# A change to a kernel

A Trainium2 kernel in raw Bass. Each change is traced through the code before it is run; then its result is given, and at the end why.

## The inputs

The reference program's inputs, by name, type and shape:

~~~text
L0_attn_x: float32 [4, 1024, 128]
L0_attn_wq: float32 [1024, 128]
L0_attn_wk: float32 [1024, 128]
L0_attn_wv: float32 [1024, 128]
L0_attn_wo: float32 [128, 1024]
L0_ffn_lin0_w: float32 [128, 128]
L0_ffn_lin0_b: float32 [128]
L0_ffn_swi1_w1: float32 [128, 128]
L0_ffn_swi1_b1: float32 [128]
L0_ffn_swi1_w2: float32 [128, 128]
L0_ffn_swi1_b2: float32 [128]
L0_ffn_gate_w: float32 [8, 128]
L0_ffn_exp_w1: float32 [8, 128, 128]
L0_ffn_exp_w3: float32 [8, 128, 128]
L0_ffn_exp_w2: float32 [8, 128, 128]
L0_ffn_sh_w1: float32 [128, 256]
L0_ffn_sh_w3: float32 [128, 256]
L0_ffn_sh_w2: float32 [256, 128]
L0_ffn_lin1_w: float32 [128, 128]
L0_ffn_lin1_b: float32 [128]
L0_ffn_swi2_w1: float32 [128, 128]
L0_ffn_swi2_b1: float32 [128]
L0_ffn_swi2_w2: float32 [128, 128]
L0_ffn_swi2_b2: float32 [128]
~~~

## The kernel

This version passes the check below. Parts that the changes do not touch are left out, as marked.

~~~python
from contextlib import ExitStack
import numpy as np
import concourse.bass as bass
from concourse import mybir
F32 = mybir.dt.float32
F16 = mybir.dt.float16
BF16 = mybir.dt.bfloat16
ALU = mybir.AluOpType
ACT = mybir.ActivationFunctionType
AX = mybir.AxisListType
P = 128
B, T, D = 4, 1024, 128
HEADS, HD = 16, 64
HALF = HD // 2
GH = P // HALF
GROUPS = HEADS // GH
TT = T // P
NT = B * TT
CH = GH * HD // P
BANK = 512
SCALE = float(HD) ** -0.5
EPS = 1e-5
NEG = -1.0e30
MSCALE = 64.0
VW = 2 * HD + 2
E, TOPK, H = 8, 4, 128
SH = 2 * H
UNITS = [(j, max(j * P, half * BANK), (half + 1) * BANK - max(j * P, half * BANK))
         for half in range(T // BANK) for j in range((half + 1) * BANK // P)]
NU = len(UNITS)
SU = NU * GH
PAIR_END = {max(i for i, (j, c, w) in enumerate(UNITS) if j == 2 * q + 1 and c <= (2 * q + 1) * P < c + w): q
            for q in range(TT // 2)}
MAXP = [(t, c, min(BANK, (t + 1) * P - c)) for t in range(TT) for c in range(0, (t + 1) * P, BANK)]
LAG = 2
NP_ = 3
ROPE_LAG = 3
NAUX = 3
def plan(slots, near, far):
    at = {}
    def put(slot, step, item):
        at.setdefault((slot, step), []).append((slot,) + item)
    for s in slots:
        w = s >= 0
        if s > 0:
            for k, item in enumerate([("tr", 1, 0), ("tr", 1, 1), ("wo", 0), ("wo", 1)]):
                put(s, 3 + k, item)
        if s in far:
            for r in range(4):
                for half in range(2):
                    put(s, w * (1 + 10 * r + half), ("qk", r // 2, r % 2, half))
        if s in near:
            for tp in range(TT // 2):
                put(s, w * (11 + 10 * tp), ("v", tp))
            for h in range(GH):
                for k in range(len(MAXP)):
                    put(s, w * (8 + (h * len(MAXP) + k) * 3 // 4), ("mx", h, k))
            put(s, w * 44, ("mt",))
        if s >= 0:
            put(s, 2 * NU + 5, ("tr", 0, 0))
            put(s, 2 * NU + 7, ("tr", 0, 1))
    if slots[-1] == GROUPS - 1:
        for item in [("tr", 1, 0), ("tr", 1, 1), ("wo", 0), ("wo", 1)]:
            put(GROUPS, 4, item)
    steps = []
    number = {}
    for s in slots:
        for u in range(SU if s >= 0 else 1):
            steps.append((s, u))
    if slots[-1] == GROUPS - 1:
        steps += [(GROUPS, u) for u in range(5)]
    for key in steps:
        for item in at.get(key, []):
            number[item] = len(number)
    assert sum(len(v) for v in at.values()) == len(number)
    return steps, at, number
def lo_on_pool(u):
    return u % 3 == 0
class Box:
    pass
class Counts:
    def __init__(self):
        self.pool, self.dve = [], []
        p = d = 0
        for k in range(SU * GROUPS):
            if lo_on_pool(k % SU):
                p += 1
            else:
                d += 1
            self.pool.append(p)
            self.dve.append(d)
COUNTS = Counts()
def attention_block(nc, M, S, b, slots, near, far):
    steps, at, number = plan(slots, near, far)
    first = slots[0]
    def loads(s):
        return sum(x in near for x in slots if x <= s)
    def ropes(s):
        return sum(x in far for x in slots if x < s)
    def bank(item):
        return number[item] % NAUX
    def taken(eng, item):
        eng.wait_ge(S.aux_free[bank(item)], number[item] // NAUX + 1)
    def ready(eng, item):
        eng.wait_ge(S.aux_ready, number[item] + 1)
    def free(item):
        return S.aux_free[bank(item)]
    def parts(U):
        return U // SU, (U % SU) // NU, U % NU
    def wait_lo(eng, U):
        if lo_on_pool(U % SU):
            eng.wait_ge(S.lo_pool, COUNTS.pool[U])
        else:
            eng.wait_ge(S.lo_dve, COUNTS.dve[U])
    last_unit = SU * len(slots) - 1 if slots[0] >= 0 else -1
    def pairs_at(s, u):
        U = SU * s + u - LAG
        if s >= 0 and 0 <= U <= last_unit and U % NU in PAIR_END:
            return [(U, 4 * (U // NU) + PAIR_END[U % NU])]
        return []
    with nc.Block() as blk:
        @blk.tensor
        def _(pe):
            def scores(U):
                s, h, u = parts(U)
                j, c, w = UNITS[u]
                p = s % 2
                if u == 0 and h == 0 and s > 0:
                    pe.wait_ge(S.row_max_in, 16 * s)
                    pe.wait_ge(S.far_in, 32 * s)
                if U >= 2:
                    pe.wait_ge(S.exp_done, U - 1)
                diagonal = c == j * P
                out = M.psS[:, U % 2, 0:w]
                nc.tensor.matmul(out, M.K1[:, p, h, j * P:(j + 1) * P], M.Q1[:, p, h, c:c + w],
                                 start=True, stop=False)
                mm = nc.tensor.matmul(out, M.K2[0:HD + 1, p, h, j * P:(j + 1) * P],
                                      M.Q2[0:HD + 1, p, h, c:c + w], start=False, stop=not diagonal)
                if diagonal:
                    mm = nc.tensor.matmul(out[:, 0:P], M.ident16[:], M.maskT[:], start=False, stop=True)
                mm.then_inc(S.scores_ready, 1)
            def weighted(U):
                s, h, u = parts(U)
                j, c, w = UNITS[u]
                wait_lo(pe, U)
                for k in range(w // P):
                    t = c // P + k
                    n = 4 * (U // NU) + t // 2
                    first = j == 0 and t % 2 == 0
                    if first and n >= 3:
                        pe.wait_ge(S.out_added, n - 2)
                    O = M.psO[:, n % 3, 256 * (t % 2):256 * (t % 2) + 2 * HD + 1]
                    nc.tensor.matmul(O, M.Phi[:, U % NP_, k * P:(k + 1) * P], M.V[:, s % 2, j, h, 0:2 * HD + 1],
                                     start=first, stop=False, skip_group_check=True)
                    mm = nc.tensor.matmul(O[:, HD:2 * HD + 1], M.Plo[:, U % NP_, k * P:(k + 1) * P],
                                          M.V[:, s % 2, j, h, HD:2 * HD + 1],
                                          start=False, stop=j == t, skip_group_check=True)
                mm.then_inc(S.weighted_done, 1)
            def side(item):
                s, kind, *a = item
                X = M.psX[:, bank(item), :]
                g = (s + (2 if kind == "qk" else 1)) % GROUPS
                p = (s + 1) % 2
                if number[item] >= NAUX:
                    pe.wait_ge(S.aux_free[bank(item)], number[item] // NAUX)
                if kind == "qk":
                    which, n, half = a
                    if s == GROUPS - 2 and which == 0 and n == 0 and half == 0:
                        pe.wait_ge(S.xq_in, 16)
                    cols = (2 * g + half) * P
                    w = M.wkq[:, which]
                    for k, (wi, xi) in enumerate([(0, 0), (0, 1), (1, 0)]):
                        mm = nc.tensor.matmul(X, w[:, wi, cols:cols + P], M.xq[:, xi, n * BANK:(n + 1) * BANK],
                                              start=k == 0, stop=k == 2)
                elif kind == "v":
                    if s == GROUPS - 1 and a[0] == 0:
                        pe.wait_ge(S.xv_in, 16)
                    for k in range(2):
                        t = 2 * a[0] + k
                        for i, (wi, xi) in enumerate([(0, 0), (1, 0), (0, 1)]):
                            mm = nc.tensor.matmul(X[:, k * 256:(k + 1) * 256], M.xv[:, xi, t * P:(t + 1) * P],
                                                  M.wv[:, wi, g * 256:(g + 1) * 256],
                                                  start=i == 0, stop=i == 2)
                elif kind == "mx":
                    h, k = a
                    t, c, w = MAXP[k]
                    if k == 0 and h % 2 == 0:
                        pe.wait_ge(S.near_in[h // 2], 48 * loads(s))
                    diagonal = c + w == (t + 1) * P
                    mm = nc.tensor.matmul(X[:, 0:w], M.Q1[:, p, h, t * P:(t + 1) * P], M.K1[:, p, h, c:c + w],
                                          start=True, stop=not diagonal)
                    if diagonal:
                        mm = nc.tensor.matmul(X[:, w - P:w], M.ident16[:], M.maskN[:], start=False, stop=True)
                elif kind == "mt":
                    pe.wait_ge(S.row_max, loads(s))
                    mm = nc.tensor.transpose(X[0:GH * TT, 0:P], M.rmax[:], M.ident[:])
                elif kind == "tr":
                    c, half = a
                    own = s - 1 if c == 1 else s
                    if half == 0:
                        pe.wait_ge(S.out_scaled, 4 * (GH * own + 2 * (c + 1)))
                    for k in range(4):
                        mm = nc.tensor.transpose(X[:, k * P:(k + 1) * P],
                                                 M.On[:, 4 * half + k, c * P:(c + 1) * P], M.ident[:])
                elif kind == "wo":
                    half = a[0]
                    og = s - 1
                    taken(pe, (og, "tr", 0, half))
                    taken(pe, (s, "tr", 1, half))
                    for k in range(4):
                        for c in range(CH):
                            t = 4 * half + k
                            mm = nc.tensor.matmul(X[:, k * P:(k + 1) * P], M.OT[:, c, t * P:(t + 1) * P],
                                                  M.wo[:, CH * og + c, :], start=c == 0, stop=c == CH - 1)
                mm.then_inc(S.aux_ready, 1)
            for s, u in steps:
                U = SU * s + u
                if 0 <= U <= last_unit:
                    scores(U)
                for item in at.get((s, u), []) if s < GROUPS else []:
                    side(item)
                if s >= 0 and 0 <= U - LAG <= last_unit:
                    weighted(U - LAG)
                for item in at.get((s, u), []) if s == GROUPS else []:
                    side(item)
        @blk.scalar
        def _(act):
            def exps(U):
                w = UNITS[U % NU][2]
                act.wait_ge(S.scores_ready, U + 1)
                if U >= NP_:
                    wait_lo(act, U - NP_)
                    act.wait_ge(S.weighted_done, U - NP_ + 1)
                nc.scalar.activation(M.P32[:, U % NP_, 0:w], M.psS[:, U % 2, 0:w], ACT.Exp, scale=SCALE)
                nc.scalar.activation(M.Phi[:, U % NP_, 0:w], M.psS[:, U % 2, 0:w], ACT.Exp,
                                     scale=SCALE).then_inc(S.exp_done, 1)
            def side(item):
                s, kind, *a = item
                X = M.psX[:, bank(item), :]
                p = (s + 1) % 2
                if kind == "qk" and a[2] == 1:
                    which, n, _ = a
                    r = 4 * ropes(s) + 2 * which + n
                    act.wait_ge(S.rope_sum, r + 1)
                    if ropes(s) > 0 and n == 0:
                        act.wait_ge(S.q_out if which else S.k_out, 16 * GH * ropes(s))
                    nc.scalar.copy(M.HL[:, which, 0:2, n * BANK:(n + 1) * BANK], M.R[:]).then_inc(S.rope_hi, 1)
                elif kind == "v":
                    ready(act, item)
                    if s > 0 and a[0] == 0:
                        act.wait_ge(S.weighted_done, SU * s)
                    nc.scalar.copy(M.V[:, p, 2 * a[0]:2 * a[0] + 2, :, HD:2 * HD],
                                   X.rearrange("p (t h d) -> p t h d", t=2, h=GH)).then_inc(S.v_hi, 1)
                elif kind == "mt":
                    ready(act, item)
                    if s > 0:
                        act.wait_ge(S.row_max_in, 16 * s)
                    nc.scalar.activation(M.mrow[:], X[0:GH * TT, 0:P], ACT.Copy, scale=1.0 / MSCALE).then_inc(free(item), 1)
                elif kind == "tr":
                    ready(act, item)
                    og = s - 1 if a[0] == 0 else s - 2
                    if og >= 0:
                        ready(act, (og + 1, "wo", 1))
                    nc.scalar.copy(M.OT[:, a[0], a[1] * BANK:(a[1] + 1) * BANK], X).then_inc(free(item), 1)
            def out_lo(Uw, n):
                O = M.psO[:, n % 3, :].rearrange("p (t c) -> p t c", t=2)
                act.wait_ge(S.weighted_done, Uw + 1)
                if n >= 2:
                    act.wait_ge(S.out_added, n - 1)
                nc.scalar.copy(M.Olo[:, n % 2], O[:, :, 0:HD]).then_inc(S.out_lo, 1)
            for s, u in steps:
                U = SU * s + u
                if 0 <= U <= last_unit:
                    exps(U)
                if s == GROUPS:
                    for Uw, n in pairs_at(s, u):
                        out_lo(Uw, n)
                for item in at.get((s, u), []):
                    if s < 0 or item[1] != "qk":
                        side(item)
                for item in at.get((s, u - ROPE_LAG), []):
                    if s >= 0 and item[1] == "qk":
                        side(item)
                if s < GROUPS:
                    for Uw, n in pairs_at(s, u):
                        out_lo(Uw, n)
        @blk.vector
        def _(dve):
            def low(U):
                w = UNITS[U % NU][2]
                dve.wait_ge(S.exp_done, U + 1)
                nc.vector.tensor_tensor(M.Plo[:, U % NP_, 0:w], M.P32[:, U % NP_, 0:w], M.Phi[:, U % NP_, 0:w],
                                        ALU.subtract).then_inc(S.lo_dve, 1)
            def side(item):
                s, kind, *a = item
                X = M.psX[:, bank(item), :]
                p = (s + 1) % 2
                if kind == "qk":
                    which, n, half = a
                    r = 4 * ropes(s) + 2 * which + n
                    cols = slice(n * BANK, (n + 1) * BANK)
                    ready(dve, item)
                    if half == 0:
                        if r > 0:
                            dve.wait_ge(S.rope_sum, r)
                        nc.vector.tensor_tensor(M.R4[:, 0, :], X, M.cos[:, cols], ALU.mult)
                        nc.vector.tensor_tensor(M.R4[:, 2, :], X, M.sin[:, cols], ALU.mult).then_inc(free(item), 1)
                    else:
                        nc.vector.tensor_tensor(M.R4[:, 1, :], X, M.sin[:, cols], ALU.mult)
                        nc.vector.tensor_tensor(M.R4[:, 3, :], X, M.cos[:, cols], ALU.mult).then_inc(free(item), 1)
                elif kind == "v":
                    dve.wait_ge(S.v_hi, 4 * (loads(s) - 1) + a[0] + 1)
                    nc.vector.tensor_tensor(M.V[:, p, 2 * a[0]:2 * a[0] + 2, :, 0:HD],
                                            X.rearrange("p (t h d) -> p t h d", t=2, h=GH),
                                            M.V[:, p, 2 * a[0]:2 * a[0] + 2, :, HD:2 * HD],
                                            ALU.subtract).then_inc(free(item), 1)
                elif kind == "mx":
                    h, k = a
                    t, c, w = MAXP[k]
                    ready(dve, item)
                    nc.vector.tensor_reduce(M.pmax[:, int(c > 0), h, t:t + 1], X[:, 0:w], AX.X, ALU.max,
                                            negate=True).then_inc(free(item), 1)
                    if h == GH - 1 and k == len(MAXP) - 1:
                        taken(dve, item)
                        if s > 0:
                            ready(dve, (s - 1, "mt"))
                        nc.vector.tensor_tensor(M.rmax[:], M.pmax[:, 0].rearrange("p h t -> p (h t)"),
                                                M.pmax[:, 1].rearrange("p h t -> p (h t)"),
                                                ALU.min).then_inc(S.row_max, 1)
                elif kind == "wo":
                    ready(dve, item)
                    y = M.y[:, bass.ds(b * TT + 4 * a[0], 4), :].rearrange("p t d -> p (t d)")
                    if s == 1:
                        nc.vector.tensor_copy(y, X).then_inc(free(item), 1)
                    else:
                        taken(dve, (s - 1, "wo", a[0]))
                        nc.vector.tensor_tensor(y, X, y, ALU.add).then_inc(free(item), 1)
            def out_add(Uw, n):
                O = M.psO[:, n % 3, :].rearrange("p (t c) -> p t c", t=2)
                dve.wait_ge(S.out_lo, n + 1)
                if n >= 2:
                    dve.wait_ge(S.out_scaled, n - 1)
                nc.vector.reciprocal(M.rsum[:, n % 2, :, :], O[:, :, 2 * HD:2 * HD + 1])
                nc.vector.tensor_tensor(M.Osum[:, n % 2], O[:, :, HD:2 * HD], M.Olo[:, n % 2],
                                        ALU.add).then_inc(S.out_added, 1)
            for s, u in steps:
                U = SU * s + u
                if 0 <= U <= last_unit and not lo_on_pool(u):
                    low(U)
                if s == GROUPS:
                    for Uw, n in pairs_at(s, u):
                        out_add(Uw, n)
                for item in at.get((s, u), []):
                    side(item)
                if s < GROUPS:
                    for Uw, n in pairs_at(s, u):
                        out_add(Uw, n)
        @blk.gpsimd
        def _(pool):
            def low(U):
                w = UNITS[U % NU][2]
                pool.wait_ge(S.exp_done, U + 1)
                nc.gpsimd.tensor_tensor(M.Plo[:, U % NP_, 0:w], M.P32[:, U % NP_, 0:w], M.Phi[:, U % NP_, 0:w],
                                        ALU.subtract).then_inc(S.lo_pool, 1)
            def rotate(item, second):
                s, kind, *a = item
                if kind != "qk" or a[2] == 0:
                    return
                which, n, _ = a
                r = 4 * ropes(s) + 2 * which + n
                cols = slice(n * BANK, (n + 1) * BANK)
                if not second:
                    taken(pool, item)
                    if r > 0:
                        pool.wait_ge(S.rope_lo, r)
                    nc.gpsimd.tensor_tensor(M.R[:, 0, :], M.R4[:, 0, :], M.R4[:, 1, :], ALU.subtract)
                    nc.gpsimd.tensor_tensor(M.R[:, 1, :], M.R4[:, 2, :], M.R4[:, 3, :],
                                            ALU.add).then_inc(S.rope_sum, 1)
                    return
                pool.wait_ge(S.rope_hi, r + 1)
                nc.gpsimd.tensor_tensor(M.HL[:, which, 2:4, cols], M.R[:], M.HL[:, which, 0:2, cols],
                                        ALU.subtract).then_inc(S.rope_lo, 1)
            def out_scale(n):
                head = n // 4
                h, q = head % GH, n % 4
                pool.wait_ge(S.out_added, n + 1)
                own = head // GH
                if q == 0 and h % 2 == 0 and own > 0:
                    ready(pool, (own - 1, "tr", 0, 1) if h == 0 else (own, "tr", 1, 1))
                nc.gpsimd.tensor_tensor(M.On[:, 2 * q:2 * q + 2, h * HD:(h + 1) * HD], M.Osum[:, n % 2],
                                        M.rsum[:, n % 2].to_broadcast([P, 2, HD]),
                                        ALU.mult).then_inc(S.out_scaled, 1)
            for s, u in steps:
                U = SU * s + u
                if 0 <= U <= last_unit and lo_on_pool(u):
                    low(U)
                for item in at.get((s, u), []):
                    rotate(item, False)
                    if s < 0:
                        rotate(item, True)
                for item in at.get((s, u - ROPE_LAG - 1), []):
                    if s >= 0:
                        rotate(item, True)
                for _, n in pairs_at(s, u):
                    out_scale(n)
        @blk.sync
        def _(sp):
            def load(s):
                p = (s + 1) % 2
                if s > 0:
                    sp.wait_ge(S.scores_ready, SU * s)
                krows = M.k_way.rearrange("k f h n -> (k f) h n")
                qrows = M.q_way.rearrange("k f h n -> (k f) h n")
                if s > first:
                    sp.wait_ge(S.k_out, 16 * GH * ropes(s))
                    sp.wait_ge(S.q_out, 16 * GH * ropes(s))
                for i in range(2):
                    h = slice(2 * i, 2 * i + 2)
                    sp.dma_start(M.K1[:, p, h], krows[:, h]).then_inc(S.near_in[i], 16)
                    sp.dma_start(M.Q1[0:HD, p, h], qrows[0:HD, h]).then_inc(S.near_in[i], 16)
                    sp.dma_start(M.Q1[HD:P, p, h], qrows[0:HD, h]).then_inc(S.near_in[i], 16)
                sp.dma_start(M.K2[0:HD, p], krows[0:HD]).then_inc(S.far_in, 16)
                sp.dma_start(M.Q2[0:HD, p], qrows[HD:P]).then_inc(S.far_in, 16)
            def send(s, which):
                way, sent = (M.q_way, S.q_out) if which else (M.k_way, S.k_out)
                sp.wait_ge(S.rope_lo, 4 * ropes(s) + 2 * which + 2)
                if which == 0 and loads(s) > 0:
                    for i in range(2):
                        sp.wait_ge(S.near_in[i], 48 * loads(s))
                    sp.wait_ge(S.far_in, 32 * loads(s))
                for h in range(GH):
                    sp.dma_start(way[:, :, h, :].rearrange("k f n -> f k n"),
                                 M.HL[h * HALF:(h + 1) * HALF, which, :, :]).then_inc(sent, 16)
            for s in slots:
                if s in near:
                    load(s)
                    if s == GROUPS - 1:
                        ready(sp, (s - 1, "v", TT // 2 - 1))
                        sp.dma_start(M.xv[:], M.x_way[:, :, bass.ds((b + 1) * T, T)]).then_inc(S.xv_in, 16)
                if s in far:
                    if s == GROUPS - 2:
                        ready(sp, (s - 1, "qk", 1, 1, 1))
                        sp.dma_start(M.xq[:], M.x_way[:, :, bass.ds((b + 1) * T, T)]).then_inc(S.xq_in, 16)
                    send(s, 0)
                    send(s, 1)
                if s in near:
                    taken(sp, (s, "mt"))
                    sp.dma_start(M.Q2[HD:HD + 1, (s + 1) % 2, :, :].rearrange("o h (t i) -> o (h t) i", i=P),
                                 M.mrow[:]).then_inc(S.row_max_in, 16)
            if far:
                sp.wait_ge(S.k_out, 16 * GH * len(far))
                sp.wait_ge(S.q_out, 16 * GH * len(far))
            sp.wait_ge(S.far_in, 32 * len(near))
            sp.wait_ge(S.row_max_in, 16 * len(near))
def block_end(nc, S):
    nc.sync.sem_clear(range(S.first, S.last + 1))
    nc.all_engine_barrier()
def load_block(nc, I, M, S, stack, sb, ps):
    xs = sb(stack, "xs", [P, NT, D], F32)
    xn = sb(stack, "xn", [P, NT, D], F32)
    xT = sb(stack, "xT", [P, 2, NT * P], F16)
    w32 = sb(stack, "w32", [P, 3, HEADS * HD], F32)
    bn = sb(stack, "bn", [P, NT, 6], F32)
    mv = sb(stack, "mv", [P, NT, 2], F32)
    std = sb(stack, "std", [P, NT], F32)
    rstd = sb(stack, "rstd", [P, NT], F32)
    psT = ps(stack, "psT", [P, 2, BANK], F32)
    NB = NT * P // BANK
    x_tiles = I["x"].rearrange("b (t p) d -> p (b t) d", p=P)
    with nc.Block() as blk:
        @blk.sync
        def _(sp):
            for b in range(B):
                sp.dma_start(xs[:, b * TT:(b + 1) * TT, :], x_tiles[:, b * TT:(b + 1) * TT, :]).then_inc(S.x_load[b], 16)
            for k, w in enumerate((I["wk"], I["wq"], I["wv"])):
                sp.dma_start(w32[:, k, :], w).then_inc(S.w_in, 16)
            sp.dma_start(M.wo[:], I["wo"]).then_inc(S.c_in, 16)
            sp.dma_start(M.cos[:], I["cos"]).then_inc(S.c_in, 16)
            sp.dma_start(M.sin[:], I["sin"]).then_inc(S.c_in, 16)
            for k in range(NB):
                sp.wait_ge(S.split_lo, k + 1)
                cols = slice(k * BANK, (k + 1) * BANK)
                sp.dma_start(M.x_way[:, :, cols], xT[:, :, cols]).then_inc(S.stored, 16)
            sp.wait_ge(S.stored, 16 * NB)
            sp.wait_ge(S.c_in, 48)
        @blk.gpsimd
        def _(pool):
            nc.gpsimd.memset(M.ident[:], 0.0)
            nc.gpsimd.memset(M.ident16[:], 0.0)
            nc.gpsimd.memset(M.maskT[:], 0.0)
            nc.gpsimd.memset(M.maskN[:], 0.0).then_inc(S.consts, 1)
            pool.wait_ge(S.consts, 1)
            for t in (M.ident, M.ident16):
                nc.gpsimd.affine_select(out=t[:], in_=t[:], compare_op=ALU.not_equal, fill=1.0, base=0,
                                        pattern=[[-1, P]], channel_multiplier=1)
            nc.gpsimd.affine_select(out=M.maskT[:], in_=M.maskT[:], compare_op=ALU.is_ge, fill=NEG, base=0,
                                    pattern=[[1, P]], channel_multiplier=-1)
            nc.gpsimd.affine_select(out=M.maskN[:], in_=M.maskN[:], compare_op=ALU.is_ge, fill=NEG, base=0,
                                    pattern=[[-1, P]], channel_multiplier=1).then_inc(S.consts, 1)
        @blk.vector
        def _(dve):
            for b in range(B):
                dve.wait_ge(S.x_load[b], 16)
                for t in range(b * TT, (b + 1) * TT):
                    last = nc.vector.bn_stats(bn[:, t, :], xs[:, t, :])
            last.then_inc(S.stats, 1)
            dve.wait_ge(S.stats, 1)
            for t in range(NT):
                last = nc.vector.bn_aggr(mv[:, t, :], bn[:, t, :])
            last.then_inc(S.stats, 1)
            dve.wait_ge(S.stats, 2)
            nc.vector.tensor_scalar(std[:], mv[:, :, 1], EPS, None, ALU.add).then_inc(S.var_ready, 1)
            dve.wait_ge(S.std_ready, 1)
            nc.vector.reciprocal(rstd[:], std[:]).then_inc(S.stats, 1)
            dve.wait_ge(S.stats, 3)
            for t in range(NT):
                nc.vector.tensor_scalar(xn[:, t, :], xs[:, t, :], mv[:, t, 0:1], rstd[:, t:t + 1],
                                        ALU.subtract, ALU.mult).then_inc(S.norm_ready, 1)
            for k in range(NB):
                dve.wait_ge(S.split_hi, k + 1)
                cols = slice(k * BANK, (k + 1) * BANK)
                nc.vector.tensor_tensor(xT[:, 1, cols], psT[:, k % 2, :], xT[:, 0, cols],
                                        ALU.subtract).then_inc(S.split_lo, 1)
            for k, dst in enumerate((M.wkq[:, 0], M.wkq[:, 1], M.wv)):
                dve.wait_ge(S.split_hi, NB + k + 1)
                last = nc.vector.tensor_tensor(dst[:, 1, :], w32[:, k, :], dst[:, 0, :], ALU.subtract)
        @blk.scalar
        def _(act):
            act.wait_ge(S.var_ready, 1)
            nc.scalar.activation(std[:], std[:], ACT.Sqrt).then_inc(S.std_ready, 1)
            for k in range(NB):
                act.wait_ge(S.turned, k + 1)
                nc.scalar.copy(xT[:, 0, k * BANK:(k + 1) * BANK], psT[:, k % 2, :]).then_inc(S.split_hi, 1)
            act.wait_ge(S.w_in, 48)
            for k, dst in enumerate((M.wkq[:, 0], M.wkq[:, 1], M.wv)):
                nc.scalar.copy(dst[:, 0, :], w32[:, k, :]).then_inc(S.split_hi, 1)
        @blk.tensor
        def _(pe):
            pe.wait_ge(S.consts, 2)
            for k in range(NB):
                pe.wait_ge(S.norm_ready, 4 * k + 4)
                if k >= 2:
                    pe.wait_ge(S.split_lo, k - 1)
                for i in range(4):
                    mm = nc.tensor.transpose(psT[:, k % 2, i * P:(i + 1) * P], xn[:, 4 * k + i, :], M.ident[:])
                mm.then_inc(S.turned, 1)
    block_end(nc, S)
def init_block(nc, M, S):
    with nc.Block() as blk:
        @blk.vector
        def _(dve):
            nc.vector.memset(M.K2[HD:HD + 1], MSCALE)
            nc.vector.memset(M.V[:, :, :, :, 2 * HD:2 * HD + 1].rearrange("p a t h o -> p (a t h) o"), 1.0)
            nc.vector.memset(M.pmax[:], 3.0e38)
        @blk.sync
        def _(sp):
            sp.dma_start(M.xq[:], M.x_way[:, :, 0:T]).then_inc(S.xq_in, 16)
            sp.dma_start(M.xv[:], M.x_way[:, :, 0:T]).then_inc(S.xv_in, 16)
            sp.wait_ge(S.xq_in, 16)
            sp.wait_ge(S.xv_in, 16)
    block_end(nc, S)
def phase_attention(nc, I, M, S, sb, ps):
    with ExitStack() as stack:
        M.wkq = sb(stack, "wkq", [P, 2, 2, HEADS * HD], F16)
        M.wv = sb(stack, "wv", [P, 2, HEADS * HD], F16)
        M.wo = sb(stack, "wo", [P, HEADS * HD // P, D], F32)
        M.cos = sb(stack, "cos", [P, T], F32)
        M.sin = sb(stack, "sin", [P, T], F32)
        M.ident16 = sb(stack, "ident16", [P, P], BF16)
        M.maskT = sb(stack, "maskT", [P, P], BF16)
        M.maskN = sb(stack, "maskN", [P, P], BF16)
        with ExitStack() as temps:
            load_block(nc, I, M, S, temps, sb, ps)
        M.K1 = sb(stack, "K1", [P, 2, GH, T], F16)
        M.Q1 = sb(stack, "Q1", [P, 2, GH, T], F16)
        M.K2 = sb(stack, "K2", [P, 2, GH, T], F16)
        M.Q2 = sb(stack, "Q2", [P, 2, GH, T], F16)
        M.V = sb(stack, "V", [P, 2, TT, GH, VW], F16)
        M.P32 = sb(stack, "P32", [P, NP_, BANK], F32)
        M.Phi = sb(stack, "Phi", [P, NP_, BANK], F16)
        M.Plo = sb(stack, "Plo", [P, NP_, BANK], F16)
        M.R4 = sb(stack, "R4", [P, 4, BANK], F32)
        M.R = sb(stack, "R", [P, 2, BANK], F32)
        M.HL = sb(stack, "HL", [P, 2, 4, T], F16)
        M.On = sb(stack, "On", [P, TT, GH * HD], F32)
        M.OT = sb(stack, "OT", [P, CH, T], F32)
        M.Olo = sb(stack, "Olo", [P, 2, 2, HD], F32)
        M.Osum = sb(stack, "Osum", [P, 2, 2, HD], F32)
        M.rsum = sb(stack, "rsum", [P, 2, 2, 1], F32)
        M.pmax = sb(stack, "pmax", [P, 2, GH, TT], F32)
        M.rmax = sb(stack, "rmax", [P, GH * TT], F32)
        M.mrow = sb(stack, "mrow", [GH * TT, P], F16)
        M.xq = sb(stack, "xq", [P, 2, T], F16)
        M.xv = sb(stack, "xv", [P, 2, T], F16)
        M.psS = ps(stack, "psS", [P, 2, BANK], F32)
# ... lines 596 to 599 left out
        block_end(nc, S)
        slots = list(range(GROUPS))
        with nc.Fori(0, B - 1) as b:
            attention_block(nc, M, S, b, slots, slots, slots)
# ... lines 604 to 616 left out
        def _(sp):
            sp.dma_start(M.x1[:], x_tiles).then_inc(S.x_load[0], 16)
            for k, w in enumerate((I["lin0_w"], I["swi1_w1"], I["swi1_w2"], I["lin1_w"], I["swi2_w1"], I["swi2_w2"])):
                sp.dma_start(M.wd[:, k, :], w).then_inc(S.w_in, 16)
            for k, w in enumerate((I["lin0_b"], I["swi1_b1"], I["swi1_b2"], I["lin1_b"], I["swi2_b1"], I["swi2_b2"])):
                sp.dma_start(M.bias[:, k:k + 1], w.rearrange("(d o) -> d o", o=1)).then_inc(S.w_in, 16)
            sp.dma_start(M.gate[:], I["gate_w"]).then_inc(S.w_in, 16)
            sp.dma_start(M.w1[:, 0:E], I["exp_w1"].rearrange("e d h -> d e h")).then_inc(S.w_in, 16)
            sp.dma_start(M.w3[:, 0:E], I["exp_w3"].rearrange("e d h -> d e h")).then_inc(S.w_in, 16)
            sp.dma_start(M.w2[:, 0:E], I["exp_w2"].rearrange("e h d -> h e d")).then_inc(S.w_in, 16)
            sp.dma_start(M.w1[:, E:E + SH // H], I["sh_w1"].rearrange("d (c h) -> d c h", h=H)).then_inc(S.w_in, 16)
            sp.dma_start(M.w3[:, E:E + SH // H], I["sh_w3"].rearrange("d (c h) -> d c h", h=H)).then_inc(S.w_in, 16)
            sp.dma_start(M.w2[:, E:E + SH // H], I["sh_w2"].rearrange("(c h) d -> h c d", h=H)).then_inc(S.w_in, 16)
            sp.wait_ge(S.w_in, 16 * 19)
        @blk.vector
        def _(dve):
            for i, src in enumerate((M.y, M.x1)):
                for t in range(NT):
                    if i == 1:
                        dve.wait_ge(S.norm_ready, t + 1)
                    last = nc.vector.bn_stats(bn[:, i, t, :], src[:, t, :])
                last.then_inc(S.stats, 1)
                dve.wait_ge(S.stats, 3 * i + 1)
                for t in range(NT):
                    last = nc.vector.bn_aggr(mv[:, i, t, :], bn[:, i, t, :])
                last.then_inc(S.stats, 1)
                dve.wait_ge(S.stats, 3 * i + 2)
                nc.vector.tensor_scalar(std[:, i], mv[:, i, :, 1], EPS, None, ALU.add).then_inc(S.var_ready, 1)
                dve.wait_ge(S.std_ready, i + 1)
                nc.vector.reciprocal(rstd[:, i], std[:, i]).then_inc(S.stats, 1)
                dve.wait_ge(S.stats, 3 * i + 3)
                for t in range(NT):
                    nc.vector.tensor_scalar(zn[:, t, :], src[:, t, :], mv[:, i, t, 0:1], rstd[:, i, t:t + 1],
                                            ALU.subtract, ALU.mult).then_inc(S.step_a, 1)
            nc.vector.memset(M.tri[:], 1.0)
        @blk.scalar
        def _(act):
            for i in range(2):
                act.wait_ge(S.var_ready, i + 1)
                nc.scalar.activation(std[:, i], std[:, i], ACT.Sqrt).then_inc(S.std_ready, 1)
            for k in range(NT // 4):
                act.wait_ge(S.turned, k + 1)
                nc.scalar.copy(M.zT[:, k * BANK:(k + 1) * BANK], psT[:, k % 2, :]).then_inc(S.turned_out, 1)
        @blk.gpsimd
        def _(pool):
            pool.wait_ge(S.x_load[0], 16)
            for t in range(NT):
                pool.wait_ge(S.step_a, t + 1)
                nc.gpsimd.tensor_tensor(M.x1[:, t, :], M.x1[:, t, :], zn[:, t, :], ALU.add).then_inc(S.norm_ready, 1)
        @blk.tensor
        def _(pe):
            for k in range(NT // 4):
                pe.wait_ge(S.step_a, NT + 4 * k + 4)
                if k >= 2:
                    pe.wait_ge(S.turned_out, k - 1)
                for i in range(4):
                    mm = nc.tensor.transpose(psT[:, k % 2, i * P:(i + 1) * P], zn[:, 4 * k + i, :], M.ident[:])
                mm.then_inc(S.turned, 1)
    block_end(nc, S)
def front_block(nc, M, S, stack, sb, ps):
# ... lines 677 to 688 left out
    NB = NT * P // BANK
    TB = BANK // P
    with nc.Block() as blk:
        @blk.tensor
        def _(pe):
            for k in range(NB + 2):
                if k < NB:
                    if k >= 2:
                        pe.wait_ge(S.step_a, k - 1)
                    nc.tensor.matmul(psH[:, k % 2, :], M.wd[:, 0, :], M.zT[:, k * BANK:(k + 1) * BANK],
                                     start=True, stop=True).then_inc(S.step_b, 1)
                if 1 <= k <= NB:
                    i = k - 1
                    pe.wait_ge(S.step_a, i + 1)
                    if i >= 2:
                        pe.wait_ge(S.step_d, i - 1)
                    nc.tensor.matmul(psG[:, i % 2, :], M.wd[:, 1, :], h0[:, i % 2, :],
                                     start=True, stop=True).then_inc(S.step_c, 1)
                    nc.tensor.matmul(psU[:, i % 2, :], M.wd[:, 2, :], h0[:, i % 2, :],
                                     start=True, stop=True).then_inc(S.step_c, 1)
                if k >= 2:
                    i = k - 2
                    pe.wait_ge(S.step_d, i + 1)
                    for t in range(TB * i, TB * i + TB):
                        mm = nc.tensor.matmul(psL[:, t, :], M.h1T[:, t * P:(t + 1) * P], M.gate[:],
                                              start=True, stop=True)
                    mm.then_inc(S.step_e, 1)
        @blk.scalar
        def _(act):
            for k in range(NB):
                act.wait_ge(S.step_b, k + 1)
                if k >= 2:
                    act.wait_ge(S.step_c, 2 * k - 2)
                nc.scalar.activation(h0[:, k % 2, :], psH[:, k % 2, :], ACT.Identity,
                                     bias=M.bias[:, 0:1]).then_inc(S.step_a, 1)
                act.wait_ge(S.step_c, 2 * k + 1)
                if k >= 2:
                    act.wait_ge(S.step_d, k - 1)
                nc.scalar.activation(sg[:, k % 2, :], psG[:, k % 2, :], ACT.Silu,
                                     bias=M.bias[:, 1:2]).then_inc(S.step_f, 1)
            act.wait_ge(S.step_g, 2)
            nc.scalar.activation(score[:], logit[:], ACT.Exp).then_inc(S.step_h, 1)
        @blk.gpsimd
        def _(pool):
            nc.gpsimd.affine_select(out=M.tri[:], in_=M.tri[:], compare_op=ALU.is_ge, fill=0.0, base=-1,
                                    pattern=[[1, E], [-1, E]], channel_multiplier=0).then_inc(S.consts, 1)
        @blk.vector
        def _(dve):
            for k in range(NB):
                dve.wait_ge(S.step_f, k + 1)
                dve.wait_ge(S.step_c, 2 * k + 2)
                nc.vector.scalar_tensor_tensor(out=M.h1T[:, k * BANK:(k + 1) * BANK], in0=psU[:, k % 2, :],
                                               scalar=M.bias[:, 2:3], in1=sg[:, k % 2, :],
                                               op0=ALU.add, op1=ALU.mult).then_inc(S.step_d, 1)
            done = [0]
            dve.wait_ge(S.step_e, NB)
            def then(ins):
                done[0] += 1
                ins.then_inc(S.step_g, 1)
                dve.wait_ge(S.step_g, done[0])
            def wide(ap):
                return ap.to_broadcast([P, NT, E])
            then(nc.vector.tensor_reduce(small[:, 0, :, 0], psL[:], AX.X, ALU.max))
            then(nc.vector.tensor_tensor(logit[:], psL[:], wide(small[:, 0]), ALU.subtract))
            dve.wait_ge(S.step_h, 1)
            then(nc.vector.tensor_reduce(small[:, 1, :, 0], score[:], AX.X, ALU.add))
            then(nc.vector.reciprocal(small[:, 2], small[:, 1]))
            then(nc.vector.tensor_tensor(score[:], score[:], wide(small[:, 2]), ALU.mult))
            own = score[:].unsqueeze(3).to_broadcast([P, NT, E, E])
            other = score[:].unsqueeze(2).to_broadcast([P, NT, E, E])
            dve.wait_ge(S.consts, 1)
            nc.vector.tensor_tensor(same[:], other, own, ALU.is_equal)
            then(nc.vector.tensor_tensor(more[:], other, own, ALU.is_gt))
            then(nc.vector.tensor_tensor(same[:], same[:], M.tri[:].unsqueeze(1).to_broadcast([P, NT, E, E]),
                                         ALU.mult))
            then(nc.vector.tensor_tensor(more[:], more[:], same[:], ALU.add))
            then(nc.vector.tensor_reduce(rank[:], more[:], AX.X, ALU.add))
            then(nc.vector.tensor_scalar(rank[:], rank[:], TOPK - 0.5, None, ALU.is_lt))
            then(nc.vector.tensor_tensor(rank[:], rank[:], score[:], ALU.mult))
            then(nc.vector.tensor_reduce(small[:, 3, :, 0], rank[:], AX.X, ALU.add))
            then(nc.vector.reciprocal(small[:, 0], small[:, 3]))
            then(nc.vector.tensor_tensor(M.comb[:], rank[:], wide(small[:, 0]), ALU.mult))
    block_end(nc, S)
def expert_block(nc, M, S, R, i):
    TB = BANK // P
    NC = SH // H
    work = [(k, c) for k in range(2) for c in [*range(E, E + NC), *range(E)]]
    W = len(work)
    with nc.Block() as blk:
        @blk.tensor
        def _(pe):
            def hidden(n):
                k, c = work[n]
                if n >= 2:
                    pe.wait_ge(S.step_b, n - 1)
                x = M.h1T[:, bass.ds((2 * i + k) * BANK, BANK)]
                nc.tensor.matmul(R.psG[:, n % 2, :], M.w1[:, c, :], x, start=True, stop=True).then_inc(S.step_a, 1)
                nc.tensor.matmul(R.psU[:, n % 2, :], M.w3[:, c, :], x, start=True, stop=True).then_inc(S.step_a, 1)
            def back(n):
                k, c = work[n]
                if c == E:
                    return
                chunks = range(n - NC + 1, n + 1) if c > E else [n]
                o = n - k * (NC - 1) - (NC - 1)
                pe.wait_ge(S.step_b, n + 1)
                if o >= 2:
                    pe.wait_ge(S.step_c, o - 1)
                for t in range(TB):
                    for m in chunks:
                        mm = nc.tensor.matmul(R.psY[:, o % 2, t * P:(t + 1) * P], R.hid[:, m % 4, t * P:(t + 1) * P],
                                              M.w2[:, work[m][1], :], start=m == chunks[0], stop=m == n)
                mm.then_inc(S.step_d, 1)
            for n in range(W + 1):
                if n < W:
                    hidden(n)
                if n >= 1:
                    back(n - 1)
        @blk.scalar
        def _(act):
            for n in range(W):
                act.wait_ge(S.step_a, 2 * n + 1)
                if n >= 2:
                    act.wait_ge(S.step_b, n - 1)
                nc.scalar.activation(R.sg[:, n % 2, :], R.psG[:, n % 2, :], ACT.Silu).then_inc(S.step_e, 1)
        @blk.vector
        def _(dve):
            def gated(n):
                dve.wait_ge(S.step_e, n + 1)
                dve.wait_ge(S.step_a, 2 * n + 2)
                o = n - 4 - (n - 4) // (E + NC) * (NC - 1) - (NC - 1)
                if n >= 4:
                    dve.wait_ge(S.step_d, max(o, 0) + 1)
                nc.vector.tensor_tensor(R.hid[:, n % 4, :], R.psU[:, n % 2, :], R.sg[:, n % 2, :],
                                        ALU.mult).then_inc(S.step_b, 1)
            def add(n):
                k, c = work[n]
                if c == E:
                    return
                o = n - k * (NC - 1) - (NC - 1)
                dve.wait_ge(S.step_d, o + 1)
                at = (2 * i + k) * TB
                if c > E:
                    nc.vector.tensor_copy(M.moe[:, bass.ds(at, TB), :].rearrange("p t d -> p (t d)"),
                                          R.psY[:, o % 2, :]).then_inc(S.step_c, 1)
                    return
                dve.wait_ge(S.step_c, o)
                for t in range(TB):
                    acc = M.moe[:, bass.ds(at + t, 1), :].rearrange("p t d -> p (t d)")
                    last = nc.vector.scalar_tensor_tensor(
                        out=acc, in0=R.psY[:, o % 2, t * P:(t + 1) * P],
                        scalar=R.comb[:, k * TB + t, c:c + 1], in1=acc, op0=ALU.mult, op1=ALU.add)
                last.then_inc(S.step_c, 1)
            nc.vector.tensor_copy(R.comb[:].rearrange("p t e -> p (t e)"),
                                  M.comb[:, bass.ds(2 * i * TB, 2 * TB), :].rearrange("p t e -> p (t e)"))
            for n in range(W + 1):
                if n < W:
                    gated(n)
                if n >= 1:
                    add(n - 1)
    block_end(nc, S)
def back_block(nc, M, S, stack, sb, ps, out):
# ... lines 850 to 863 left out
    NB = NT * P // BANK
    TB = BANK // P
# ... lines 866 to 868 left out
        def _(pe):
            for k in range(NB + 3):
                if k < NB:
                    if k >= 2:
                        pe.wait_ge(S.step_b, k - 1)
                    for t in range(TB):
                        mm = nc.tensor.transpose(psM[:, k % 2, t * P:(t + 1) * P], M.moe[:, TB * k + t, :], M.ident[:])
                    mm.then_inc(S.step_a, 1)
                if 1 <= k <= NB:
                    i = k - 1
                    pe.wait_ge(S.step_b, i + 1)
                    if i >= 1:
                        pe.wait_ge(S.step_d, i)
                    nc.tensor.matmul(psH[:], M.wd[:, 3, :], mT[:, i % 2, :], start=True, stop=True).then_inc(S.step_c, 1)
                if 2 <= k <= NB + 1:
                    i = k - 2
                    pe.wait_ge(S.step_d, i + 1)
                    if i >= 2:
                        pe.wait_ge(S.step_g, i - 1)
                    nc.tensor.matmul(psG[:, i % 2, :], M.wd[:, 4, :], h3[:, i % 2, :],
                                     start=True, stop=True).then_inc(S.step_e, 1)
                    nc.tensor.matmul(psU[:, i % 2, :], M.wd[:, 5, :], h3[:, i % 2, :],
                                     start=True, stop=True).then_inc(S.step_e, 1)
                if k >= 3:
                    i = k - 3
                    pe.wait_ge(S.step_g, i + 1)
                    if i >= 1:
                        pe.wait_ge(S.norm_ready, i)
                    for t in range(TB):
                        mm = nc.tensor.transpose(psN[:, t * P:(t + 1) * P], h4[:, i % 2, t * P:(t + 1) * P], M.ident[:])
                    mm.then_inc(S.step_h, 1)
        @blk.scalar
        def _(act):
            for k in range(NB + 2):
                if k < NB:
                    act.wait_ge(S.step_a, k + 1)
                    if k >= 2:
                        act.wait_ge(S.step_c, k - 1)
                    nc.scalar.copy(mT[:, k % 2, :], psM[:, k % 2, :]).then_inc(S.step_b, 1)
                if 1 <= k <= NB:
                    i = k - 1
                    act.wait_ge(S.step_c, i + 1)
                    if i >= 2:
                        act.wait_ge(S.step_e, 2 * i - 2)
                    nc.scalar.activation(h3[:, i % 2, :], psH[:], ACT.Identity,
                                         bias=M.bias[:, 3:4]).then_inc(S.step_d, 1)
                if k >= 2:
                    i = k - 2
                    act.wait_ge(S.step_e, 2 * i + 1)
                    if i >= 2:
                        act.wait_ge(S.step_g, i - 1)
                    nc.scalar.activation(sg[:, i % 2, :], psG[:, i % 2, :], ACT.Silu,
                                         bias=M.bias[:, 4:5]).then_inc(S.step_f, 1)
            act.wait_ge(S.var_ready, 1)
            nc.scalar.activation(std[:], std[:], ACT.Sqrt).then_inc(S.std_ready, 1)
        @blk.vector
        def _(dve):
            for k in range(NB + 1):
                if k < NB:
                    dve.wait_ge(S.step_f, k + 1)
                    dve.wait_ge(S.step_e, 2 * k + 2)
                    if k >= 2:
                        dve.wait_ge(S.step_h, k - 1)
                    nc.vector.scalar_tensor_tensor(out=h4[:, k % 2, :], in0=psU[:, k % 2, :],
                                                   scalar=M.bias[:, 5:6], in1=sg[:, k % 2, :],
                                                   op0=ALU.add, op1=ALU.mult).then_inc(S.step_g, 1)
                if k >= 1:
                    i = k - 1
                    dve.wait_ge(S.step_h, i + 1)
                    for t in range(TB):
                        nc.vector.bn_stats(bn[:, TB * i + t, :], psN[:, t * P:(t + 1) * P])
                    nc.vector.tensor_copy(hn[:, TB * i:TB * i + TB, :].rearrange("p t d -> p (t d)"),
                                          psN[:]).then_inc(S.norm_ready, 1)
            dve.wait_ge(S.norm_ready, NB)
            for t in range(NT):
                last = nc.vector.bn_aggr(mv[:, t, :], bn[:, t, :])
            last.then_inc(S.stats, 1)
            dve.wait_ge(S.stats, 1)
            nc.vector.tensor_scalar(std[:], mv[:, :, 1], EPS, None, ALU.add).then_inc(S.var_ready, 1)
            dve.wait_ge(S.std_ready, 1)
            nc.vector.reciprocal(rstd[:], std[:]).then_inc(S.stats, 1)
            dve.wait_ge(S.stats, 2)
            for t in range(NT):
                nc.vector.tensor_scalar(hn[:, t, :], hn[:, t, :], mv[:, t, 0:1], rstd[:, t:t + 1],
                                        ALU.subtract, ALU.mult).then_inc(S.split_hi, 1)
        @blk.gpsimd
        def _(pool):
            for t in range(NT):
                pool.wait_ge(S.split_hi, t + 1)
                nc.gpsimd.tensor_tensor(M.x1[:, t, :], M.x1[:, t, :], hn[:, t, :], ALU.add).then_inc(S.split_lo, 1)
        @blk.sync
        def _(sp):
            for k in range(NB):
                sp.wait_ge(S.split_lo, TB * (k + 1))
                sp.dma_start(out_tiles[:, TB * k:TB * k + TB, :], M.x1[:, TB * k:TB * k + TB, :]).then_inc(S.stored, 16)
            sp.wait_ge(S.stored, 16 * NB)
def phase_ffn(nc, I, M, S, sb, ps, out):
    with ExitStack() as stack:
# ... lines 967 to 982 left out
        with ExitStack() as temps:
            R = Box()
# ... lines 985 to 994 left out
def build(nc, I, out):
    with ExitStack() as top:
        numbers = []
        def sem(name):
            x = top.enter_context(nc.semaphore(name))
            numbers.append(x.num)
            return x
        def sb(stack, name, shape, dt):
            return stack.enter_context(nc.sbuf_tensor(name, shape, dt))
        def ps(stack, name, shape, dt):
            return stack.enter_context(nc.psum_tensor(name, shape, dt))
        S = Box()
# ... lines 1007 to 1050 left out
        M = Box()
        M.ident = sb(top, "ident", [P, P], F32)
        M.y = sb(top, "y", [P, NT, D], F32)
        M.x_way = nc.dram_tensor("x_way", (P, 2, NT * P), F16, kind="Internal").ap()
        M.k_way = nc.dram_tensor("k_way", (4, HALF, GH, T), F16, kind="Internal").ap()
        M.q_way = nc.dram_tensor("q_way", (4, HALF, GH, T), F16, kind="Internal").ap()
        phase_attention(nc, I, M, S, sb, ps)
        phase_ffn(nc, I, M, S, sb, ps, out)
def rotary_table():
    inv = np.float32(1.0) / np.float32(10000.0) ** (np.arange(0, HD, 2, dtype=np.float32) / np.float32(HD))
    angle = np.outer(np.arange(T, dtype=np.float32), inv.astype(np.float32)).astype(np.float32)
    cos, sin = np.cos(angle).astype(np.float32), np.sin(angle).astype(np.float32)
    return (np.ascontiguousarray(np.tile(cos.T, (GH, 1))), np.ascontiguousarray(np.tile(sin.T, (GH, 1))))
def by_halves(w):
    w = w.reshape(GROUPS, GH, 2, HALF, D).transpose(4, 0, 2, 1, 3)
    return np.ascontiguousarray(w.reshape(D, HEADS * HD))
def kernel(**inputs):
    import concourse.bacc as bacc
    from concourse.bass_utils import run_bass_kernel_spmd
    a = {name.removeprefix("L0_ffn_").removeprefix("L0_attn_"): np.asarray(v) for name, v in inputs.items()
         if name != "L0_attn_x"}
    laid = {name: np.ascontiguousarray(v) for name, v in a.items() if name not in ("wq", "wk", "wv", "wo", "gate_w")}
    laid["x"] = np.ascontiguousarray(np.asarray(inputs["L0_attn_x"]))
    laid["wq"], laid["wk"] = by_halves(a["wq"]), by_halves(a["wk"])
# ... lines 1075 to 1079 left out
    I = {name: nc.dram_tensor(f"in_{name}", v.shape, mybir.dt.from_np(v.dtype), kind="ExternalInput").ap()
         for name, v in laid.items()}
    out = nc.dram_tensor("out", (B, T, D), F32, kind="ExternalOutput").ap()
# ... lines 1083 to 1086 left out
~~~

## The check

Each version is built for the chip and then run in the instruction-level simulator with its race detector on. The run must end, and the outputs must be finite and agree with the reference within bounds. A version can fail by a data race, a semaphore race, a deadlock, NaN or inf, wrong values, a read of memory that it has not written, or a refusal by the build. The simulator fills memory that was never written with NaN and refuses most reads of bytes that still belong to an earlier tile. The race detector takes semaphore waits and drains, with what follows from them, as order. Queue order serves between TensorE's matmuls and transposes, except in the row-tile case below; on another engine it does not order a compute instruction's write after an earlier compute instruction's read, whatever the distance. It also counts as data races, when nothing orders them, two engines on one PSUM bank and 32-partition quadrant, reads included; two matmuls from different row tiles of one tiling mode into one bank and quadrant; and two Pool instructions in which different Q7 cores both read or both write the same 16 partitions, the cores being counted from each operand's start partition. A wait on an engine's compute instruction covers its earlier compute instructions. Most reads of SBUF or PSUM bytes last written under another tensor's name are refused, padding included.

## Change 1, to the kernel above

~~~diff
--- before.py
+++ after.py
@@ -32,8 +32,8 @@
 PAIR_END = {max(i for i, (j, c, w) in enumerate(UNITS) if j == 2 * q + 1 and c <= (2 * q + 1) * P < c + w): q
             for q in range(TT // 2)}
 MAXP = [(t, c, min(BANK, (t + 1) * P - c)) for t in range(TT) for c in range(0, (t + 1) * P, BANK)]
-LAG = 2
-NP_ = 3
+LAG = 4
+NP_ = 6
 ROPE_LAG = 3
 NAUX = 3
 def plan(slots, near, far):
~~~

### Trace

1. The diff has one hunk with two constants.
- `LAG` 2→4 moves `weighted(U - LAG)` on PE. It also moves `pairs_at`, which places `out_lo` on ACT, `out_add` on DVE and `out_scale` on Pool.
- `NP_` 3→6 widens the rings of `P32`, `Phi` and `Plo`, and changes the waits in `exps`. Semaphores concerned: `exp_done`, `lo_pool`, `lo_dve`, `weighted_done`, `out_lo`, `out_added`, `out_scaled`.

2. Constants: `HALF`=32, `GH`=4, `GROUPS`=4, `CH`=2. `UNITS` holds j=0..3 for half 0 and j=0..7 for half 1, so `NU`=12 and `SU`=48. `PAIR_END` = {1:0, 3:1, 9:2, 11:3}, so the last pair of each head ends on its last unit.

3. Does the wider ring fit? Bytes per partition:
- ident 512 and y 16384 give 16896.
- wkq 8192, wv, wo, cos, sin 16384, three 256-byte constants 768: 42240.
- K1, Q1, K2, Q2 65536: 107776. V 16640: 124416.
- P32 12288, Phi 6144, Plo 6144: 148992.
- R4 8192, R 4096, HL 16384, On 8192, OT 8192: 194048.
- Olo, Osum 2048; rsum, pmax, rmax, mrow 656; xq, xv 8192: 204944.
The Trainium skill's SBUF page gives about 208 KiB usable, 212992 bytes. About 8 KB remains, so it fits.

4. Is a ring slot reused too early? At U=6, slot 0, `exps` runs `wait_lo(act, U - NP_)` for low(0) and `act.wait_ge(S.weighted_done, U - NP_ + 1)`, value 1, for weighted(0). The low pass reads P32, and weighted reads Phi and Plo. At U=47, slot 5, the same waits name unit 41. `low(U)` overwrites Plo only after `exp_done` U+1, which follows ACT's wait on `weighted_done`. Those lines order every reuse.

5. Does the exp wait stall PE in slot 0? weighted(0) is issued at step 4, and exps(6) needs it; scores(6) comes at step 6. In general weighted(U-6) is issued at step U-2, before scores(U). No cycle.

6. Is a psO slot reclaimed safely? weighted(4) starts pairs 2 and 3 at step 8. Pair 3 waits `out_added` 1, which comes from pair 0, ended at unit 1 and handled at step 5. weighted(12), at step 16, starts pairs 4 and 5 with waits of 2 and 3. Pair 2 ended at unit 9, handled at step 13. The distances between weighted and its readers keep their order.

7. Do the mid-slot transposes have their inputs? `put(s, 2 * NU + 5, ("tr", 0, 0))` is step 29. In slot 0 it waits `out_scaled` 8, which is pair 7, ended at unit 23. PE issues weighted(23) at step 27, so the transpose comes later in PE's stream.

8. What of the first-chunk transposes of the next slot? `put(s, 3 + k, item)` places `("tr", 1, 0)` at step 3 of slot s. For s=1, own=0 and c=1, so `pe.wait_ge(S.out_scaled, 4 * (GH * own + 2 * (c + 1)))` asks for 16. The sixteenth increment is out_scale(15). That waits `out_added` 16, whose add waits `out_lo` 16, whose copy waits `weighted_done` 48, the increment of weighted(47).

9. When is weighted(47) issued? U-LAG=47 gives U=51, which is slot 1, u=3. Within a step below `GROUPS`, PE runs `scores(U)`, then `side(item)`, then `weighted(U - LAG)`. At (1,3), PE has issued weighted up to 46 (at (1,2)), issues scores(51), then stops in the side wait. weighted(47) sits behind that wait in PE's own queue. Before the change, U-2=47 fell at u=1, two steps ahead of it.

10. Could another increment supply the sixteenth? `out_scaled` is raised only once per pair in `out_scale`, and pair 15 is tied by `pairs_at` to Uw=47. The waits for `out_lo` and `weighted_done` have exact counts, so 15 is the most that can be reached. PE's sequencer does not pass a waiting instruction to reach a later matmul; the skill's reordering covers only LDWEIGHTS pull-ahead. The cycle therefore holds on every schedule.

11. Remaining places. In the tail, `steps += [(GROUPS, u) for u in range(5)]` gives weighted(188..191) at u=0..3, and the side items at u=4 come after. `v` in slot s>0 at step 11 waits `weighted_done` 48s, issued at step 3. Neither is a fault. The prologue call is left out; its slots are not guessed, and the loop call has `slots = list(range(GROUPS))`, which contains slot 1.

12. Weighing: space fits, and the ring and psO reuses are closed by their waits. The one fault is certain: PE at slot 1, step 3 waits for `out_scaled` 16, which depends on weighted(47) queued after it. The forecast is that all engines come to rest there in the first attention iteration, a deadlock.

Verdict before the run: it deadlocks (chance of passing: 2 in 100).

### Result

The version deadlocked.

~~~text
DeadlockException: Deadlock detected!
simulate(): machine quiescent with 31 timeline(s) still parked — deadlock:
  core 0 I-1672: parked on SemWait { wait: SyncWait { sync_type: semaphore, id: 107, ant_name: Some("out_scaled"), wait_mode: sem_ge_imm, wait_value: Some(16), wait_reg: None }, receive_overhead_ns: 29 }
  core 0 I-4299: parked on SemWait { wait: SyncWait { sync_type: semaphore, id: 108, ant_name: Some("aux_ready"), wait_mode: sem_ge_imm, wait_value: Some(66), wait_reg: None }, receive_overhead_ns: 8 }
  core 0 I-5520: parked on SemWait { wait: SyncWait { sync_type: semaphore, id: 105, ant_name: Some("out_lo"), wait_mode: sem_ge_imm, wait_value: Some(16), wait_reg: None }, receive_overhead_ns: 11 }
  core 0 I-6435: parked on SemWait { wait: SyncWait { sync_type: semaphore, id: 106, ant_
~~~

## Trying a fix

Steps 8 to 10 found it: I-1672 is PE's `out_scaled` 16. ACT also blocks: I-4299, `aux_ready` 66, is item 65, that transpose (63 items in slot 0, two `qk`), ahead of the `out_lo` copy that I-5520 awaits. The item must move past step 3 on both engines.

~~~diff
--- before.py
+++ after.py
@@ -45,5 +45,5 @@
         if s > 0:
             for k, item in enumerate([("tr", 1, 0), ("tr", 1, 1), ("wo", 0), ("wo", 1)]):
-                put(s, 3 + k, item)
+                put(s, LAG + k, item)
         if s in far:
             for r in range(4):
~~~

The four items move to steps 4 to 7. At step 3 PE issues weighted(47), ACT runs `out_lo` for pair 15, and DVE and Pool finish it, all before the transpose at step 4. The `qk` items at steps 1 and 2 and the `mx` items from step 8 keep the numbering and the psX banks unchanged. The tail already stands at step 4. The remaining risk is a fault hidden later or in the left-out calls; the printed ring waits make that unlikely. Chance of passing: 92 in 100.

The patched version passed the check.

The pass confirms that moving the four items to steps 4 to 7 ends the deadlock and that `LAG = 4` with `NP_ = 6` fits and runs (the patched version was not run on a chip). The patch cures the fault and keeps both constants. A `LAG` of 6 would need further mends: `2 * NU + 5` and `range(5)` stay fixed.

## Why change 1 failed

An engine runs its queue in order, and a wait in it holds back the work behind it. Before the change, `LAG = 2` put unit 47 and its `out_lo`, `out_add` and `out_scale` at step 1, ahead of the transpose at step 3. A chip would hang too: the same waits can never be met, and the Trainium skill's page on debugging hangs names unsatisfiable waits as a usual cause.

The trace in hindsight. Steps 8 to 10 decided it and hold: the wait, the pair and PE's order of side before weighted are as the code has them.

The account was incomplete in one place. Step 8 tied `out_lo` only to `weighted_done` 48 and did not see that ACT's own transpose copy also stands ahead of `out_lo` in step 3. So step 12's "The one fault" names only PE's part: issuing `weighted` before `side` on PE alone would have left ACT blocked.

The patched version keeps `NP_ = 6` and passed, so its run also bears out step 3's finding that the rings fit and step 4's that their reuse is ordered. Step 11 rightly left the unprinted prologue call alone and rested on the printed `slots = list(range(GROUPS))`.

To carry over. When a software-pipeline lag grows, find each side item pinned to a fixed step and check, in every engine's queue, that the delayed work which the item needs is issued before the wait that needs it. Falling in the same step is not enough when side items are issued first.
